# A change to a kernel

A Trainium2 kernel in raw Bass. Each change is traced through the code before it is run; then its result is given, and at the end why.

## The inputs

From the reference program:

~~~python
kernel_name = 'mk_gnn_ffn_d1_gnn_r32_6f23ae'
~~~

The reference program's inputs, by name, type and shape:

~~~text
x: float32 [3125, 256]
src: int32 [50000]
dst: int32 [50000]
edge_weight: float32 [50000]
L0_gnn_W1: float32 [256, 256]
L0_gnn_b1: float32 [256]
L0_gnn_ln_g1: float32 [256]
L0_gnn_ln_b1: float32 [256]
L0_gnn_W2: float32 [256, 256]
L0_gnn_b2: float32 [256]
L0_gnn_ln_g2: float32 [256]
L0_gnn_ln_b2: float32 [256]
L0_ffn_gate_w: float32 [256, 16]
L0_ffn_gate_b: float32 [16]
L0_ffn_w1: float32 [16, 256, 512]
L0_ffn_b1: float32 [16, 512]
L0_ffn_w2: float32 [16, 512, 256]
L0_ffn_b2: float32 [16, 256]
L0_ffn_gamma: float32 [256]
L0_ffn_beta: float32 [256]
~~~

## The kernel

This version passes the check below. Parts that the changes do not touch are left out, as marked.

~~~python
from contextlib import ExitStack
import concourse.bass as bass
from concourse import mybir
F32 = mybir.dt.float32
BF16 = mybir.dt.bfloat16
I32 = mybir.dt.int32
U32 = mybir.dt.uint32
U16 = mybir.dt.uint16
ALU = mybir.AluOpType
ACT = mybir.ActivationFunctionType
AX_X = mybir.AxisListType.X
P = 128
N, D, E = 3125, 256, 50000
EXPERTS, F = 16, 512
EPS = 1e-5
KD, KF = D // P, F // P
NT = -(-N // P)
LAST = N - (NT - 1) * P
ET = -(-E // P)
EFULL = E // P
EREST = E - EFULL * P
EC = -(-ET // P)
GROUP = 8
RING = 2 * GROUP
STEPS = -(-(ET + NT - 1) // RING) * RING
BANKS, BANK = 8, 512
SLOTS, SLOT = 4, BANK
HOT = 4 * GROUP
ITERS = STEPS // RING
FLUSH = 3
UNITS = ITERS + NT
UN = 5
BLOCKS = (2 * N + EXPERTS * (P - 1)) // P
ROWS = BLOCKS * P
RARE = 6
def program(nc, x, src, dst, edge_weight, gw1, gb1, gg1, gn1, gw2, gb2, gg2, gn2,
            gate_w, gate_b, ew1, eb1, ew2, eb2, gamma, beta, out):
    tables = [nc.dram_tensor(f"scaled_rows{k}", ((NT + 1) * P, D), F32, kind="Internal").ap() for k in range(2)]
    x1_dram = nc.dram_tensor("after_gnn_plus_beta", ((NT + 1) * P, D), F32, kind="Internal").ap()
    rows_in = nc.dram_tensor("expert_rows_in", (ROWS, D), F32, kind="Internal").ap()
    rows_out = nc.dram_tensor("expert_rows_out", (ROWS, D), F32, kind="Internal").ap()
    with ExitStack() as outer:
        def sem(name):
            return outer.enter_context(nc.semaphore(name))
        def keep(name, shape, dt=F32):
            return outer.enter_context(nc.sbuf_tensor(name, shape, dt))
# ... lines 47 to 56 left out
        used = keep("used", [P, 1], I32)
        w_off = keep("w_off", [P, BLOCKS], I32)
        ps = outer.enter_context(nc.psum_tensor("ps", [P, BANKS * BANK], F32))
        ps_slot = ps[:, :]
# ... lines 61 to 66 left out
        with ExitStack() as ctx:
            def sb(name, shape, dt=F32):
                return ctx.enter_context(nc.sbuf_tensor(name, shape, dt))
# ... lines 70 to 72 left out
def gnn(nc, sem, g):
# ... lines 74 to 78 left out
    with ExitStack() as ctx:
        def sb(name, shape, dt=F32):
            return ctx.enter_context(nc.sbuf_tensor(name, shape, dt))
        h = sb("h", [P, NT + 1, D])
        xin = sb("xin", [P, NT + 1, D])
        scaled = sb("scaled", [P, NT + 1, D])
# ... lines 85 to 105 left out
        unit_tile = sb("unit_tile", [P, UNITS + 1], I32)
        unit_wait = sb("unit_wait", [P, UNITS + 1], U16)
        left = sb("left", [P, 1], I32)
        setup_mem = ctx.enter_context(ExitStack())
        def tmp(name, shape, dt=F32):
            return setup_mem.enter_context(nc.sbuf_tensor(name, shape, dt))
# ... lines 112 to 116 left out
        before = tmp("before", [P, EC, NT], BF16)
# ... lines 118 to 145 left out
        with nc.Block() as block:
            @block.sync
            def _(sp):
# ... lines 149 to 179 left out
                for k in range(RARE // 2):
                    r = (BLOCKS - RARE + 2 * k) * P
                    sp.dma_start(g["rows_out"][r:r + 2 * P, :].rearrange("(p a) d -> p (a d)", a=2),
                                 zeros[:, :]).then_inc(g["zeroed_out"], 16)
# ... lines 184 to 218 left out
            def _(dve):
                n = [0]
                def link(ins):
                    n[0] += 1
                    ins.then_inc(v, 1)
                    dve.wait_ge(v, n[0])
# ... lines 225 to 262 left out
                link(dve.tensor_scalar(unit_tile[:, 1:UNITS + 1], unit_f[:, :], float(NT), None, ALU.add))
                link(dve.tensor_scalar(unit_wait[:, 0:UNITS], begun_units[:, 1:UNITS + 1], 1.0, None, ALU.add))
                link(dve.tensor_copy(left[:, :], begun_units[:, ITERS + FLUSH - 1:ITERS + FLUSH]))
                dve.wait_ge(x_in, 32)
# ... lines 267 to 276 left out
                for k in range(3):
                    now = w_rest[:, :] if k else wgt[:, :]
                    link(dve.tensor_copy(w_parts[:, :, k:k + 1].rearrange("p s c -> p (s c)"), now))
                    if k < 2:
# ... lines 281 to 286 left out
            def _(act):
                act.wait_ge(var_ready, 1)
                act.activation(rstd[:, :], mv[:, :, 1], ACT.Sqrt, bias=eps[:, 0:1]).then_inc(std_ready, 1)
# ... lines 290 to 311 left out
        PAIRS = -(-NT // 2)
        with nc.Block() as block:
            @block.vector
            def _(dve):
                dve.memset(scratch[:, 0:1], 0.0).then_inc(hot_free, HOT)
                with dve.Fori(0, STEPS // HOT) as i:
                    dve.sem_clear(dv)
                    for g in range(HOT // GROUP):
                        dve.wait_ge(hot_free, i * HOT + (g + 1) * GROUP)
                        dve.tensor_tensor(w_group[:, g, :, :], w_parts[:, bass.ds(i * HOT + g * GROUP, GROUP), :],
                                          zeros_b[:, 0:4 * GROUP].rearrange("p (s c) -> p s c", c=4), ALU.add)
                        dve.tensor_tensor(rel_group[:, g, :], rel[:, bass.ds(i * HOT + g * GROUP, GROUP)],
                                          zeros[:, 0:GROUP], ALU.add).then_inc(dv, 1)
                        dve.wait_ge(dv, g + 1)
# ... lines 326 to 341 left out
            def _(pe):
                pe.matmul(ps_deg, ones[:, :], zeros_b[:, 0:4 * NT], start=True, stop=False, skip_group_check=True)
                regs = [pe.alloc_register(f"deg_{k}") for k in range(GROUP)]
                with pe.Fori(0, STEPS // HOT) as i:
                    for k in range(HOT):
                        g, m = k // GROUP, k % GROUP
                        if m == 0:
                            pe.reg_load(regs, deg_off[0:1, bass.ds(i * HOT + k, GROUP)])
                            pe.wait_ge(hot_ready, i * (HOT // GROUP) + (g + 1))
                        off = pe.snap(regs[m], min_val=0, max_val=4 * NT - 4 + 7 * BANK)
                        mm = pe.matmul(ps_slot[:, bass.ds(off, 4)], hot[:, k, :], w_group[:, g, m, :],
                                       start=False, stop=False, skip_group_check=True)
                        if m == GROUP - 1:
# ... lines 355 to 361 left out
                def mark(c):
                    w = min(2, NT - 2 * c) * D
                    act.activation(ps_mark[c % len(ps_mark)][:, 0:w], h[:, 2 * c:2 * c + w // D, :].rearrange("p n d -> p (n d)"),
                                   ACT.Identity, bias=zeros[:, 0:1], scale=0.0).then_inc(marked, 1)
# ... lines 366 to 378 left out
            def _(sp):
                for c in range(NT // UN):
                    sp.wait_ge(table_made, UN * (c + 1))
                    sp.dma_start(tables[0][UN * P * c:UN * P * (c + 1), :].rearrange("(n p) d -> p n d", p=P),
                                 scaled[:, UN * c:UN * (c + 1), :]).then_inc(table_out, 16)
                sp.wait_ge(table_out, 16 * (NT // UN))
                sp.wait_ge(g["zeroed_out"], 16 * (RARE // 2))
                sp.wait_ge(small_in, 16 * 11)
        setup_mem.close()
        rows = sb("rows", [P, RING, D])
        smat = sb("smat", [P, RING, P])
        u = sb("u", [P, D])
        ut = sb("ut", [P, KD, P])
        y = sb("y", [P, D])
        z = sb("z", [P, D])
        x1s = sb("x1s", [P, D])
        x1b = sb("x1b", [P, D])
        ps_t, ps_y, ps_bad = (ps_slot[:, k * BANK:k * BANK + D] for k in (4, 5, 6))
        def layer_pass(q):
            bias, gain, shift = vec[:, 3 * q, :], vec[:, 3 * q + 1, :], vec[:, 3 * q + 2, :]
            ring_free, s_ready, slot_free, evac, u_ready, turned, ut_ready, y_ps, tile_done, stored, v = (
                sem(f"{n}_layer{q}") for n in ("ring_free", "s_ready", "slot_free", "evac", "u_ready", "turned", "ut_ready",
                                         "y_ps", "tile_done", "stored", "unit_chain"))
            landed = [sem(f"landed{q}_{k}") for k in range(RING)]
            target = x1_dram if q else tables[1]
            with nc.Block() as block:
                @block.gpsimd
                def _(pool):
                    for s in range(STEPS):
                        k = s % RING
                        if k % GROUP == 0 and s >= RING:
                            pool.wait_ge(ring_free, s + GROUP)
                        pool.indirect_dma_start(
                            rows[:, k, :], None, tables[q][0:NT * P, :],
                            bass.IndirectOffsetOnAxis(ap=src_i[:, s:s + 1].bitcast(U32), axis=0)).then_inc(landed[k], 16)
                @block.tensor
                def _(pe):
                    if q == 0:
                        for b in range(SLOTS):
                            mm = pe.matmul(ps_slot[:, SLOT * b:SLOT * b + D], ones[:, :], zeros_b[:, :],
                                           start=True, stop=False, skip_group_check=True)
                    pe.matmul(ps_y, ones[:, :], zeros_b[:, :], start=True, stop=True).then_inc(y_ps, 1)
                    regs = [pe.alloc_register(f"slot{q}_{k}") for k in range(GROUP)]
                    last = [pe.alloc_register(f"last{q}_{k}") for k in range(2)]
                    def steps(i, g):
                        pe.reg_load(regs, slot_off[0:1, bass.ds(i * RING + g * GROUP, GROUP)])
                        for k in range(2):
                            pe.reg_load(last[k], node_next[0:1, bass.ds(i * RING + (g * GROUP + SLOTS * (k + 1) - 1), 1)])
                        for k in range(GROUP):
                            if k % SLOTS == 0:
                                pe.wait_ge(slot_free, pe.snap(last[k // SLOTS], min_val=1, max_val=NT))
                            b = g * GROUP + k
                            pe.wait_ge(s_ready, i * RING + (b + 1))
                            pe.wait_ge(landed[b], i * 16 + 16)
                            off = pe.snap(regs[k], min_val=0, max_val=(SLOTS - 1) * SLOT)
                            pe.matmul(ps_slot[:, bass.ds(off, D)], smat[:, b, :], rows[:, b, :],
                                      start=False, stop=False, skip_group_check=True).then_inc(ring_free, 1)
                    def turn_u(i):
                        pe.wait_ge(u_ready, i + 1)
                        for c in range(KD):
                            mm = pe.transpose(ps_t[:, c * P:(c + 1) * P], u[:, c * P:(c + 1) * P], ident[:, :])
                        mm.then_inc(turned, 1)
                    def product(i):
                        pe.wait_ge(ut_ready, i + 1)
                        for c in range(KD):
                            mm = pe.matmul(ps_y, ut[:, c, :], wmat[:, q, c, :], start=(c == 0), stop=(c == KD - 1))
                        mm.then_inc(y_ps, 1)
                    with pe.Fori(0, ITERS) as i:
                        steps(i, 0)
                        turn_u(i)
                        steps(i, 1)
                        product(i)
                    with pe.Fori(ITERS, ITERS + FLUSH) as i:
                        turn_u(i)
                        product(i)
                    more = pe.alloc_register(f"more_pe{q}")
                    pe.reg_load(more, left[0:1, 0:1])
                    with pe.If(pe.snap(more, min_val=0, max_val=NT) < NT):
                        with pe.Fori(ITERS + FLUSH, UNITS) as i:
                            turn_u(i)
                            product(i)
                @block.scalar
                def _(act):
                    regs = [act.alloc_register(f"end{q}_{k}") for k in range(GROUP)]
                    for t in range(NT):
                        if t % GROUP == 0:
                            m = min(GROUP, NT - t)
                            act.reg_load(regs[0:m], ends[0:1, t:t + m])
                        s = (t % SLOTS) * SLOT
                        act.wait_ge(ring_free, act.snap(regs[t % GROUP], min_val=RING, max_val=RING + STEPS))
                        act.activation(sums[:, t, :], ps_slot[:, s:s + D], ACT.Copy).then_inc(evac, 1)
                        act.wait_ge(evac, t + 2)
                        act.activation(ps_slot[:, s:s + D], zeros[:, 0:D], ACT.Copy).then_inc(slot_free, 1)
                @block.vector
                def _(dve):
                    n = [0]
                    def link(ins):
                        n[0] += 1
                        ins.then_inc(v, 1)
                        dve.wait_ge(v, n[0])
                    def tile(a, t):
                        return a[:, bass.ds(t, 1), :].rearrange("p a d -> p (a d)")
                    def guard(a):
                        link(dve.tensor_scalar(ps_bad, a, 0.0, 0.0, ALU.mult, ALU.not_equal))
                        link(dve.copy_predicated(a, ps_bad.bitcast(I32), zeros[:, 0:D]))
                    def norm():
                        var, w, r, a, fin = (small[:, k:k + 1] for k in (1, 2, 3, 4, 5))
                        dve.tensor_scalar(fin, var, 3.0e38, None, ALU.is_le)
                        link(dve.tensor_scalar(w, var, EPS, 3.0e38, ALU.add, ALU.min))
                        link(dve.tensor_scalar(r.bitcast(I32), w.bitcast(I32), -0.5, 1597463007.0, ALU.mult, ALU.add))
                        for less in (3.0, 12.0, 768.0):
                            link(dve.scalar_tensor_tensor(a, r, w, r, ALU.mult, ALU.mult))
                            link(dve.scalar_tensor_tensor(r, a, less, r, ALU.subtract, ALU.mult))
                        link(dve.tensor_scalar(a, r, -1.0 / 8192.0, fin, ALU.mult, ALU.mult))
                        return a
                    def build(i, g):
                        dve.wait_ge(ring_free, i * RING + (g + 1) * GROUP)
                        for k in range(g * GROUP, (g + 1) * GROUP):
                            dve.tensor_scalar(smat[:, k, :], iota[:, 0:P], rel[:, bass.ds(i * RING + k, 1)],
                                              wgt[:, bass.ds(i * RING + k, 1)], ALU.is_equal, ALU.mult).then_inc(s_ready, 1)
                    unit_regs = [dve.alloc_register(f"unit{q}_{k}") for k in range(2)]
                    wait_reg = dve.alloc_register(f"unit_wait{q}")
                    def take_turned(i):
                        dve.wait_ge(turned, i + 1)
                        dve.tensor_copy(ut[:, :, :].rearrange("p c q -> p (c q)"), ps_t).then_inc(ut_ready, 1)
                    def unit(i, early):
                        dve.reg_load(unit_regs, unit_tile[0:1, bass.ds(i, 2)])
                        dve.reg_load(wait_reg, unit_wait[0:1, bass.ds(i, 1)])
                        prev, cur = (dve.snap(r, min_val=0, max_val=NT) for r in unit_regs)
                        dve.sem_clear(v)
                        n[0] = 0
                        dve.wait_ge(y_ps, i + 1)
                        dve.scalar_tensor_tensor(y[:, :], ps_y, dis[:, bass.ds(prev, 1)], bias, ALU.mult, ALU.add).then_inc(v, 1)
                        n[0] += 1
                        dve.wait_ge(evac, dve.snap(wait_reg, min_val=1, max_val=NT + 1))
                        dve.tensor_tensor(u[:, :], tile(sums, cur), tile(scaled, cur), ALU.add).then_inc(u_ready, 1)
                        dve.wait_ge(v, n[0])
                        guard(y[:, :])
                        link(dve.bn_stats(stats[:, :], y[:, :]))
                        link(dve.bn_aggr(small[:, 0:2], stats[:, :]))
                        if early:
                            take_turned(i)
                        r = norm()
                        link(dve.scalar_tensor_tensor(y[:, :], y[:, :], small[:, 0:1], gain, ALU.subtract, ALU.mult))
                        link(dve.scalar_tensor_tensor(y[:, :], y[:, :], r, shift, ALU.mult, ALU.add))
                        guard(y[:, :])
                        link(dve.scalar_tensor_tensor(z[:, :], y[:, :], 0.0, tile(h, prev), ALU.max, ALU.add))
                        guard(z[:, :])
                        dve.wait_ge(stored, i * 16 + 16)
                        if q == 0:
                            dve.tensor_scalar(tile(scaled, prev), z[:, :], dis[:, bass.ds(prev, 1)], None,
                                              ALU.mult).then_inc(tile_done, 1)
                            dve.tensor_copy(tile(h, prev), z[:, :])
                        else:
                            dve.tensor_tensor(x1s[:, :], z[:, :], tile(xin, prev), ALU.add).then_inc(v, 1)
                            n[0] += 1
                            dve.wait_ge(v, n[0])
                            dve.tensor_tensor(x1b[:, :], x1s[:, :], beta[:, :], ALU.add).then_inc(tile_done, 1)
                            link(dve.bn_stats(stats[:, :], x1s[:, :]))
                            link(dve.bn_aggr(small[:, 0:2], stats[:, :]))
                            r = norm()
                            dve.tensor_scalar(tile(x2, prev), x1s[:, :], small[:, 0:1], r, ALU.subtract, ALU.mult)
                        if not early:
                            take_turned(i)
                    for k, s in enumerate((ring_free, slot_free, evac, stored)):
                        dve.memset(scratch[:, k:k + 1], 0.0).then_inc(s, (RING, SLOTS, 1, 16)[k])
                    with dve.Fori(0, ITERS) as i:
                        build(i, 0)
                        build(i, 1)
                        unit(i, False)
                    with dve.Fori(ITERS, ITERS + FLUSH) as i:
                        unit(i, True)
                    more = dve.alloc_register(f"more_dve{q}")
                    dve.reg_load(more, left[0:1, 0:1])
                    with dve.If(dve.snap(more, min_val=0, max_val=NT) < NT):
                        with dve.Fori(ITERS + FLUSH, UNITS) as i:
                            unit(i, True)
                @block.sync
                def _(sp):
                    reg = sp.alloc_register(f"unit_sp{q}")
                    def store(i):
                        sp.reg_load(reg, unit_tile[0:1, bass.ds(i, 1)])
                        t = sp.snap(reg, min_val=0, max_val=NT)
                        sp.wait_ge(tile_done, i + 1)
                        sp.dma_start(target[bass.ds(t * P, P), :], x1b[:, :] if q else
                                     scaled[:, bass.ds(t, 1), :].rearrange("p a d -> p (a d)")).then_inc(stored, 16)
                    with sp.Fori(0, ITERS + FLUSH) as i:
                        store(i)
                    sp.wait_ge(stored, 16 * (ITERS + FLUSH + 1))
                    more = sp.alloc_register(f"more_sp{q}")
                    sp.reg_load(more, left[0:1, 0:1])
                    with sp.If(sp.snap(more, min_val=0, max_val=NT) < NT):
                        with sp.Fori(ITERS + FLUSH, UNITS) as i:
                            store(i)
                        sp.wait_ge(stored, 16 * (UNITS + 1))
        layer_pass(0)
        layer_pass(1)
def gate(nc, sem, g, sb):
    x2, ident, logits, ps_slot, gwt, gbias, w1, w2 = (
        g[n] for n in ("x2", "ident", "logits", "ps_slot", "gwt", "gbias", "w1", "w2"))
    x2_turned, x2t_ready, logit_ps, logits_out = (
        sem(n) for n in ("x2_turned", "x2t_ready", "logit_ps", "logits_out"))
    x2t = sb("x2t", [P, 2, KD, P])
    ps_x = [ps_slot[:, k * BANK:k * BANK + D] for k in range(2)]
    ps_l = [ps_slot[:, k * BANK:k * BANK + EXPERTS] for k in (2, 3)]
    with nc.Block() as block:
        @block.tensor
        def _(pe):
            def turn_x2(t):
                if t >= 2:
                    pe.wait_ge(x2t_ready, t - 1)
                for c in range(KD):
                    mm = pe.transpose(ps_x[t % 2][:, c * P:(c + 1) * P], x2[:, t, c * P:(c + 1) * P], ident[:, :])
                mm.then_inc(x2_turned, 1)
            turn_x2(0)
            for t in range(NT):
                if t + 1 < NT:
                    turn_x2(t + 1)
                pe.wait_ge(x2t_ready, t + 1)
                if t >= 2:
                    pe.wait_ge(logits_out, t - 1)
                for c in range(KD):
                    mm = pe.matmul(ps_l[t % 2], x2t[:, t % 2, c, :], gwt[:, c, :], start=(c == 0), stop=(c == KD - 1))
                mm.then_inc(logit_ps, 1)
        @block.scalar
        def _(act):
            for t in range(NT):
                act.wait_ge(x2_turned, t + 1)
                if t >= 2:
                    act.wait_ge(logit_ps, t - 1)
                act.activation(x2t[:, t % 2, :, :].rearrange("p c q -> p (c q)"), ps_x[t % 2], ACT.Copy).then_inc(x2t_ready, 1)
        @block.vector
        def _(dve):
            for t in range(NT):
                dve.wait_ge(logit_ps, t + 1)
                dve.tensor_tensor(logits[:, t, :], ps_l[t % 2], gbias[:, :], ALU.add).then_inc(logits_out, 1)
        @block.sync
        def _(sp):
            for e in range(EXPERTS):
                sp.dma_start(w1[:, e * KD * F:(e + 1) * KD * F].rearrange("p (k f) -> p k f", k=KD),
                             g["ew1"][e].rearrange("(k p) f -> p k f", p=P)).then_inc(g["w_in"], 16)
            for e in range(EXPERTS):
                sp.dma_start(w2[:, e * KF * D:(e + 1) * KF * D].rearrange("p (k f) -> p k f", k=KF),
                             g["ew2"][e].rearrange("(k p) f -> p k f", p=P)).then_inc(g["w_in"], 16)
def route(nc, sem, g, logits, sb):
    ones, below = g["ones"], g["below"]
    slot_id, top_w, w_off, ps_a, ps_b = g["slot_id"], g["top_w"], g["w_off"], g["ps_a"], g["ps_b"]
    one = [sb(f"one{k}", [P, NT, EXPERTS]) for k in range(2)]
    cand = sb("cand", [P, NT, EXPERTS])
    work = sb("work", [P, NT, EXPERTS])
    both = sb("both", [P, NT, EXPERTS], BF16)
    best = sb("best", [P, 2, NT])
    which = sb("which", [P, 2, NT])
    eids = sb("eids", [P, EXPERTS])
    live = sb("live", [P, NT])
    carry = sb("carry", [P, NT + 1, EXPERTS])
    count_i = sb("count_i", [P, EXPERTS], I32)
    nblk = sb("nblk", [P, 2, EXPERTS])
    blk_end = sb("blk_end", [P, EXPERTS])
    blk_start = sb("blk_start", [P, EXPERTS])
    bnum = sb("bnum", [P, BLOCKS])
    over = sb("over", [P, BLOCKS, EXPERTS])
    eid_b = sb("eid_b", [P, BLOCKS])
    slot_f = sb("slot_f", [P, 2, NT])
    gap = sb("gap", [P, NT])
    eg = sb("eg", [P, NT])
# ... lines 645 to 649 left out
    def over_e(a):
        return a.rearrange("p (n e) -> p n e", e=1).to_broadcast(row)
    def over_n(a):
        return a.rearrange("p (n e) -> p n e", n=1).to_broadcast(row)
    with nc.Block() as block:
        @block.gpsimd
        def _(pool):
            pool.iota(eids[:, :], pattern=[[1, EXPERTS]], base=0, channel_multiplier=0,
                      allow_small_or_imprecise_dtypes=True).then_inc(rc, 1)
            pool.iota(bnum[:, :], pattern=[[1, BLOCKS]], base=0, channel_multiplier=0,
                      allow_small_or_imprecise_dtypes=True).then_inc(rc, 1)
            pool.memset(neg[:, :, :], -3.4e38).then_inc(rc, 1)
            pool.memset(live[:, :], 1.0).then_inc(rc, 1)
            pool.wait_ge(rc, 4)
            pool.affine_select(out=live[:, :], in_=live[:, :], compare_op=ALU.is_gt, fill=0.0, base=N,
                               pattern=[[-P, NT]], channel_multiplier=-1).then_inc(rc, 1)
        @block.tensor
        def _(pe):
            pe.wait_ge(ready, 1)
            both2 = both[:, :, :].rearrange("p n e -> p (n e)")
            pe.matmul(ps_a[:, 0:NT * EXPERTS], below[:, :], both2, start=True, stop=True)
            pe.matmul(ps_b[:, 0:NT * EXPERTS], ones[:, :], both2, start=True, stop=True).then_inc(counted, 1)
        @block.scalar
        def _(act):
            act.wait_ge(gapped, 1)
            act.activation(eg[:, :], gap[:, :], ACT.Exp).then_inc(ex, 1)
        @block.vector
        def _(dve):
            n = [0]
            def link(ins):
                n[0] += 1
                ins.then_inc(v, 1)
                dve.wait_ge(v, n[0])
            dve.wait_ge(rc, 5)
            for k in range(2):
                link(dve.tensor_reduce(best[:, k, :], logits[:, :, :], AX_X, ALU.max))
                link(dve.tensor_tensor(cand[:, :, :], logits[:, :, :], over_e(best[:, k, :]), ALU.is_equal))
                link(dve.tensor_scalar(cand[:, :, :], cand[:, :, :], -float(EXPERTS), float(EXPERTS), ALU.mult, ALU.add))
                link(dve.tensor_tensor(cand[:, :, :], cand[:, :, :], over_n(eids[:, :]), ALU.add))
                link(dve.tensor_reduce(which[:, k, :], cand[:, :, :], AX_X, ALU.min))
                link(dve.tensor_scalar(which[:, k, :], which[:, k, :], EXPERTS - 1.0, None, ALU.min))
                link(dve.tensor_tensor(one[k][:, :, :], over_n(eids[:, :]), over_e(which[:, k, :]), ALU.is_equal))
                if k == 0:
                    link(dve.tensor_copy(flag[:, :, :], one[0][:, :, :]))
                    link(dve.copy_predicated(logits[:, :, :], flag[:, :, :], neg[:, :, :]))
            dve.tensor_tensor(gap[:, :], best[:, 1, :], best[:, 0, :], ALU.subtract).then_inc(gapped, 1)
            link(dve.tensor_tensor(work[:, :, :], one[0][:, :, :], one[1][:, :, :], ALU.add))
            dve.tensor_tensor(both[:, :, :], work[:, :, :], over_e(live[:, :]), ALU.mult).then_inc(ready, 1)
            dve.wait_ge(ex, 1)
            link(dve.tensor_scalar(top_w[:, 0, :], eg[:, :], 1.0, None, ALU.add))
            link(dve.reciprocal(top_w[:, 0, :], top_w[:, 0, :]))
            link(dve.tensor_tensor(top_w[:, 1, :], top_w[:, 0, :], eg[:, :], ALU.mult))
            link(dve.memset(carry[:, 0, :], 0.0))
            dve.wait_ge(counted, 1)
            for t in range(NT):
                link(dve.tensor_tensor(carry[:, t + 1, :], carry[:, t, :], ps_b[:, t * EXPERTS:(t + 1) * EXPERTS], ALU.add))
            link(dve.tensor_scalar(nblk[:, 0, :], carry[:, NT, :], P - 1.0, None, ALU.add))
            link(dve.tensor_copy(count_i[:, :], nblk[:, 0, :]))
            link(dve.tensor_scalar(count_i[:, :], count_i[:, :], 7, None, ALU.logical_shift_right))
            link(dve.tensor_copy(nblk[:, 1, :], count_i[:, :]))
            link(dve.tensor_tensor_scan(blk_end[:, :], nblk[:, 1, :], carry[:, 0, :], 0.0, ALU.add, ALU.add))
            link(dve.tensor_copy(g["used"][:, :], blk_end[:, EXPERTS - 1:EXPERTS]))
            link(dve.tensor_tensor(blk_start[:, :], blk_end[:, :], nblk[:, 1, :], ALU.subtract))
            link(dve.tensor_scalar(blk_start[:, :], blk_start[:, :], float(P), None, ALU.mult))
            link(dve.tensor_tensor(work[:, :, :], carry[:, 0:NT, :],
                                   ps_a[:, 0:NT * EXPERTS].rearrange("p (n e) -> p n e", e=EXPERTS), ALU.add))
            link(dve.tensor_tensor(work[:, :, :], work[:, :, :], over_n(blk_start[:, :]), ALU.add))
            for k in range(2):
                link(dve.tensor_tensor(cand[:, :, :], work[:, :, :], one[k][:, :, :], ALU.mult))
                link(dve.tensor_reduce(slot_f[:, k, :], cand[:, :, :], AX_X, ALU.add))
            link(dve.tensor_copy(slot_id[:, :, :], slot_f[:, :, :]))
            wide = [P, BLOCKS, EXPERTS]
            link(dve.tensor_tensor(over[:, :, :], bnum[:, :].rearrange("p (b e) -> p b e", e=1).to_broadcast(wide),
                                   blk_end[:, :].rearrange("p (b e) -> p b e", b=1).to_broadcast(wide), ALU.is_ge))
            link(dve.tensor_reduce(eid_b[:, :], over[:, :, :], AX_X, ALU.add))
            link(dve.tensor_scalar(eid_b[:, :], eid_b[:, :], EXPERTS - 1.0, None, ALU.min))
            link(dve.tensor_copy(w_off[:, :], eid_b[:, :]))
def experts(nc, sem, g):
    used = g["used"]
    ident, x2, slot_id, top_w, w_off = g["ident"], g["x2"], g["slot_id"], g["top_w"], g["w_off"]
    rows_in, rows_out, x1_dram, out = g["rows_in"], g["rows_out"], g["x1_dram"], g["out"]
    ps_slot, ps_a, ps_b, ps_c, ps_d = g["ps_slot"], g["ps_a"], g["ps_b"], g["ps_c"], g["ps_d"]
    ring = 4
    usual = BLOCKS - RARE
    assert usual % ring == 2
    def more(eng, name):
        reg = eng.alloc_register(f"used_{name}")
        eng.reg_load(reg, used[0:1, 0:1])
        return eng.snap(reg, min_val=0, max_val=BLOCKS) > usual
    with ExitStack() as ctx:
        def sb(name, shape, dt=F32):
            return ctx.enter_context(nc.sbuf_tensor(name, shape, dt))
        with ExitStack() as inner:
            def sbi(name, shape, dt=F32):
                return inner.enter_context(nc.sbuf_tensor(name, shape, dt))
            w1, w2, w_in = g["w1"], g["w2"], g["w_in"]
            b1r = sbi("b1r", [EXPERTS * KF, P])
            b1t = sbi("b1t", [P, EXPERTS * KF])
            b2b = sbi("b2b", [P, EXPERTS * D])
            xb = sbi("xb", [P, ring, D])
            xt = sbi("xt", [P, 2, KD, P])
            w1s = sbi("w1s", [P, 2, KD, F])
            hidt = sbi("hidt", [P, 2, KF, P])
            yb = sbi("yb", [P, 2, D])
            unused = sbi("unused", [P, 2])
            unused_done = sem("unused_done")
            scattered, b_in = sem("scattered"), sem("b_in")
            b1_ps, b1_ready = sem("b1_ps"), sem("b1_ready")
            xb_in = [sem(f"xb_in{k}") for k in range(ring)]
            x_turned, xt_ready, w1_ready, h_ps, hidt_ready, out_ps, y_ready = (
                sem(n) for n in ("x_turned", "xt_ready", "w1_ready", "h_ps", "hidt_ready", "out_ps", "y_ready"))
            y_out = [sem(f"y_out{k}") for k in range(2)]
            with nc.Block() as block:
                @block.gpsimd
                def _(pool):
                    pool.wait_ge(g["zeroed_rows"], 16 * (ROWS // P // 2))
                    for t in range(NT):
                        m = P if t < NT - 1 else LAST
                        for k in range(2):
                            pool.indirect_dma_start(
                                rows_in[:, :], bass.IndirectOffsetOnAxis(ap=slot_id[0:m, k, t:t + 1].bitcast(U32), axis=0),
                                x2[0:m, t, :], None).then_inc(scattered, 16)
                    pool.wait_ge(scattered, 32 * NT)
                @block.sync
                def _(sp):
                    sp.dma_start(b1r[:, :], g["eb1"].rearrange("e (c p) -> (e c) p", p=P)).then_inc(b_in, 16)
                    sp.dma_start(b2b[:, :], g["eb2"].rearrange("(a e) d -> a (e d)", a=1).to_broadcast([P, EXPERTS * D])).then_inc(b_in, 16)
                    sp.wait_ge(scattered, 32 * NT)
                    def load(b, k):
                        sp.dma_start(xb[:, k, :], rows_in[bass.ds(b * P, P), :]).then_inc(xb_in[k], 16)
                    def store(b, k):
                        sp.wait_ge(y_ready, b + 3)
                        sp.dma_start(rows_out[bass.ds(b * P, P), :], yb[:, k % 2, :]).then_inc(y_out[k % 2], 16)
                    for k in range(ring):
                        load(k, k)
                    with sp.Fori(0, usual // ring) as i:
                        for k in range(ring):
                            sp.wait_ge(x_turned, i * ring + (k + 1))
                            load(i * ring + (k + ring), k)
                            store(i * ring + k, k)
                    for k in range(2):
                        store(usual - 2 + k, k)
                    for k in range(2):
                        sp.wait_ge(y_out[k], 16 * (usual // 2 + 1))
                    with sp.If(more(sp, "sp")):
                        for b in range(usual + 2, BLOCKS):
                            sp.wait_ge(x_turned, b - ring + 1)
                            load(b, b % ring)
                        for b in range(usual, BLOCKS):
                            store(b, b)
                        for k in range(2):
                            sp.wait_ge(y_out[k], 16 * (BLOCKS // 2 + 1))
                px, ph, py = ([ps_slot[:, (2 * j + k) * BANK:(2 * j + k) * BANK + w] for k in range(2)]
                              for j, w in enumerate((D, F, D)))
                pb = ps_slot[:, 0:EXPERTS * KF]
                @block.tensor
                def _(pe):
                    pe.wait_ge(b_in, 32)
                    pe.transpose(pb, b1r[:, :], ident[0:EXPERTS * KF, 0:EXPERTS * KF]).then_inc(b1_ps, 1)
                    pe.wait_ge(b1_ready, 1)
                    regs = [pe.alloc_register(f"expert{k}") for k in range(ring)]
                    def turn_x(b, q, loads):
                        pe.wait_ge(xb_in[q], loads * 16)
                        for c in range(KD):
                            mm = pe.transpose(px[q % 2][:, c * P:(c + 1) * P], xb[:, q, c * P:(c + 1) * P], ident[:, :])
                        mm.then_inc(x_turned, 1)
                    def up(b, s):
                        pe.wait_ge(w1_ready, b + 1)
                        pe.wait_ge(xt_ready, b + 1)
                        for f in range(KF):
                            for c in range(KD):
                                mm = pe.matmul(ph[s][:, f * P:(f + 1) * P], w1s[:, s, c, f * P:(f + 1) * P], xt[:, s, c, :],
                                               start=(c == 0), stop=(c == KD - 1))
                        mm.then_inc(h_ps, 1)
                    def down(b, s, e):
                        pe.wait_ge(hidt_ready, b + 1)
                        pe.wait_ge(y_ready, b + 1)
                        for c in range(KF):
                            mm = pe.matmul(py[s], hidt[:, s, c, :], w2[:, bass.ds(e * (KF * D) + c * D, D)],
                                           start=(c == 0), stop=(c == KF - 1))
                        mm.then_inc(out_ps, 1)
                    def expert(k):
                        return pe.snap(regs[k], min_val=0, max_val=EXPERTS - 1)
                    turn_x(0, 0, 1)
                    turn_x(1, 1, 1)
                    up(0, 0)
                    pe.wait_ge(w_in, 32 * EXPERTS)
                    pe.reg_load(regs[0:2], w_off[0:1, 0:2])
                    for b in range(2):
                        up(b + 1, (b + 1) % 2)
                        turn_x(b + 2, b + 2, 1)
                        down(b, b, expert(b))
                    def four_blocks(i):
                        pe.reg_load(regs, w_off[0:1, bass.ds(i * ring + 2, ring)])
                        for k in range(ring):
                            b = i * ring + (2 + k)
                            up(b + 1, (1 + k) % 2)
                            turn_x(b + 2, k, i + 2)
                            down(b, k % 2, expert(k))
                    with pe.Fori(0, usual // ring) as i:
                        four_blocks(i)
                    with pe.If(more(pe, "pe")):
                        with pe.Fori(usual // ring, BLOCKS // ring - 1) as i:
                            four_blocks(i)
                        pe.reg_load(regs[0:2], w_off[0:1, BLOCKS - 2:BLOCKS])
                        up(BLOCKS - 1, 1)
                        down(BLOCKS - 2, 0, expert(0))
                        down(BLOCKS - 1, 1, expert(1))
                @block.scalar
                def _(act):
# ... lines 860 to 863 left out
                    def stage(k):
                        e = act.snap(regs[k], min_val=0, max_val=EXPERTS - 1)
                        act.activation(w1s[:, k, :, :].rearrange("p c f -> p (c f)"), w1[:, bass.ds(e * (KD * F), KD * F)],
                                       ACT.Copy).then_inc(w1_ready, 1)
                    def copy_x(b, s):
                        act.wait_ge(x_turned, b + 1)
                        act.activation(xt[:, s, :, :].rearrange("p c q -> p (c q)"), px[s], ACT.Copy).then_inc(xt_ready, 1)
                    act.reg_load(regs, w_off[0:1, 0:2])
                    for k in range(2):
                        stage(k)
                        copy_x(k, k)
                    def two_blocks(i):
                        act.reg_load(regs, w_off[0:1, bass.ds(i * 2 + 2, 2)])
                        for k in range(2):
                            act.wait_ge(h_ps, i * 2 + (k + 1))
                            act.activation(unused[:, k:k + 1], g["eps"][:, :], ACT.Copy).then_inc(unused_done, 1)
                            stage(k)
                            copy_x(i * 2 + (2 + k), k)
                    with act.Fori(0, usual // 2) as i:
                        two_blocks(i)
                    with act.If(more(act, "act")):
                        with act.Fori(usual // 2, BLOCKS // 2 - 1) as i:
                            two_blocks(i)
                @block.vector
                def _(dve):
# ... lines 889 to 895 left out
                    def relu_h(b, s, e):
                        dve.wait_ge(h_ps, b + 1)
                        for c in range(KF):
                            ins = dve.tensor_scalar(hidt[:, s, c, :], ph[s][:, c * P:(c + 1) * P],
                                                    b1t[:, bass.ds(e * KF + c, 1)], 0.0, ALU.add, ALU.max)
                        ins.then_inc(hidt_ready, 1)
                    def add_b2(b, s, e, uses):
                        dve.wait_ge(y_out[s], uses * 16)
                        dve.wait_ge(out_ps, b + 1)
                        dve.tensor_tensor(yb[:, s, :], py[s], b2b[:, bass.ds(e * D, D)], ALU.add).then_inc(y_ready, 1)
                    def expert(k):
                        return dve.snap(regs[k], min_val=0, max_val=EXPERTS - 1)
                    dve.reg_load(regs[0:2], w_off[0:1, 0:2])
                    relu_h(0, 0, expert(0))
                    relu_h(1, 1, expert(1))
                    add_b2(0, 0, expert(0), 1)
                    with dve.Fori(0, usual // 2 - 1) as i:
                        dve.reg_load(regs, w_off[0:1, bass.ds(i * 2 + 1, 3)])
                        for k in range(2):
                            relu_h(i * 2 + (2 + k), k, expert(k + 1))
                            add_b2(i * 2 + (1 + k), (1 + k) % 2, expert(k), i + (1 + k))
                    dve.reg_load(regs[0:1], w_off[0:1, usual - 1:usual])
                    add_b2(usual - 1, 1, expert(0), usual // 2)
                    with dve.If(more(dve, "dve")):
                        for b in range(usual, BLOCKS):
                            dve.reg_load(regs[0:1], w_off[0:1, b:b + 1])
                            relu_h(b, b % 2, expert(0))
                            add_b2(b, b % 2, expert(0), b // 2 + 1)
        combine(nc, sem, g, sb)
def combine(nc, sem, g, sb):
# ... lines 926 to 940 left out
    with nc.Block() as block:
        @block.gpsimd
        def _(pool):
            pool.memset(ya[:, UN - 1, :, :], 0.0).then_inc(padded, 1)
            pool.wait_ge(padded, 1)
            for t in range(NT):
                m = P if t < NT - 1 else LAST
                if t >= UN:
                    pool.wait_ge(done, t - UN + 1)
                for k in range(2):
                    pool.indirect_dma_start(
                        ya[0:m, t % UN, k, :], None, rows_out[:, :],
                        bass.IndirectOffsetOnAxis(ap=slot_id[0:m, k, t:t + 1].bitcast(U32), axis=0)
                    ).then_inc(fetched[t % UN], 16)
        @block.sync
        def _(sp):
            sp.dma_start(gam[:, :], g["gamma"].rearrange("(a d) -> a d", a=1).to_broadcast([P, D])).then_inc(gb_in, 16)
            for t in range(NT + UN - 1):
# ... lines 959 to 963 left out
                if d >= 0:
                    m = P if d < NT - 1 else LAST
                    sp.wait_ge(done, d + 1)
                    sp.dma_start(out[d * P:d * P + m, :], res[0:m, d % UN, :]).then_inc(stored[d % UN], 16)
# ... lines 968 to 970 left out
        def _(act):
            for t in range(NT):
                act.wait_ge(var_ready, t + 1)
                act.activation(std[:, t % 2:t % 2 + 1], mv[:, t % 2, 1:2], ACT.Sqrt, bias=g["eps"][:, 0:1]).then_inc(std_ready, 1)
# ... lines 975 to 978 left out
            def link(ins):
                n[0] += 1
                ins.then_inc(cv, 1)
                dve.wait_ge(cv, n[0])
# ... lines 983 to 1001 left out
_INS = ["x", "src", "dst", "edge_weight", "L0_gnn_W1", "L0_gnn_b1", "L0_gnn_ln_g1", "L0_gnn_ln_b1", "L0_gnn_W2",
        "L0_gnn_b2", "L0_gnn_ln_g2", "L0_gnn_ln_b2", "L0_ffn_gate_w", "L0_ffn_gate_b", "L0_ffn_w1", "L0_ffn_b1",
        "L0_ffn_w2", "L0_ffn_b2", "L0_ffn_gamma", "L0_ffn_beta"]
def kernel(**inputs):
# ... lines 1006 to 1011 left out
    for name in _INS:
        a = _np.ascontiguousarray(inputs[name])
        arrays[f"in_{name}_dram"] = a
        args.append(nc.dram_tensor(f"in_{name}_dram", a.shape, _mybir.dt.from_np(a.dtype), kind="ExternalInput").ap())
    args.append(nc.dram_tensor("out_0_dram", (N, D), _mybir.dt.float32, kind="ExternalOutput").ap())
    program(nc, *args)
    r = _run(nc, [arrays], core_ids=[0])
    return r.results[0]["out_0_dram"]
~~~

## The check

Each version is built for the chip and then run in the instruction-level simulator with its race detector on. The run must end, and the outputs must be finite and agree with the reference within bounds. A version can fail by a data race, a semaphore race, a deadlock, NaN or inf, wrong values, a read of memory that it has not written, or a refusal by the build. The simulator fills memory that was never written with NaN and refuses most reads of bytes that still belong to an earlier tile.

## Change 1, to the kernel above

~~~diff
--- before.py
+++ after.py
@@ -453,7 +453,7 @@
                         product(i)
                     more = pe.alloc_register(f"more_pe{q}")
                     pe.reg_load(more, left[0:1, 0:1])
-                    with pe.If(pe.snap(more, min_val=0, max_val=NT) < NT):
+                    with pe.If(pe.snap(more, min_val=0, max_val=NT) < NT + 1):
                         with pe.Fori(ITERS + FLUSH, UNITS) as i:
                             turn_u(i)
                             product(i)
@@ -550,7 +550,7 @@
                         unit(i, True)
                     more = dve.alloc_register(f"more_dve{q}")
                     dve.reg_load(more, left[0:1, 0:1])
-                    with dve.If(dve.snap(more, min_val=0, max_val=NT) < NT):
+                    with dve.If(dve.snap(more, min_val=0, max_val=NT) < NT + 1):
                         with dve.Fori(ITERS + FLUSH, UNITS) as i:
                             unit(i, True)
                 @block.sync
@@ -567,7 +567,7 @@
                     sp.wait_ge(stored, 16 * (ITERS + FLUSH + 1))
                     more = sp.alloc_register(f"more_sp{q}")
                     sp.reg_load(more, left[0:1, 0:1])
-                    with sp.If(sp.snap(more, min_val=0, max_val=NT) < NT):
+                    with sp.If(sp.snap(more, min_val=0, max_val=NT) < NT + 1):
                         with sp.Fori(ITERS + FLUSH, UNITS) as i:
                             store(i)
                         sp.wait_ge(stored, 16 * (UNITS + 1))
@@ -735,7 +735,7 @@
     def more(eng, name):
         reg = eng.alloc_register(f"used_{name}")
         eng.reg_load(reg, used[0:1, 0:1])
-        return eng.snap(reg, min_val=0, max_val=BLOCKS) > usual
+        return eng.snap(reg, min_val=0, max_val=BLOCKS) > 0
     with ExitStack() as ctx:
         def sb(name, shape, dt=F32):
             return ctx.enter_context(nc.sbuf_tensor(name, shape, dt))
~~~

### Trace

1. The diff, hunk by hunk.
   - PE tail of `layer_pass`: the `If` bound becomes `NT + 1`. It touches `turn_u`, `product`, `ps_t`, `ps_y`, `turned`, `y_ps`.
   - DVE tail: same bound. It touches `unit(i, True)`, hence `u`, `y`, `z`, `scaled`, `h`, `x1b`, `x2`.
   - SP tail: same bound. It touches `store(i)`, `stored`, `tile_done`.
   - `more` in `experts`: `> usual` becomes `> 0`, on SP, PE, ACT and DVE. Blocks 58 to 63 are affected.

2. Numbers: NT=25, STEPS=416, ITERS=26, FLUSH=3, UNITS=51, BLOCKS=64, usual=58. `left` is at most 25 < 26, so units 29 to 50 now always run in both layers. `used` is above 0 for 6250 routed rows, so the expert tails run on all four engines alike.

3. Can the expert tail starve? Main PE work ends with `turn_x` 59, `up` 58, `down` 57. `four_blocks(14)` does `up` 59..62, `turn_x` 60..63, `down` 58..61; then `up` 63 and `down` 62, 63. SP loads 60..63, waiting for `x_turned` 57..60, and 60 is already reached. Block 60 is the 16th load of slot 0, matching `i + 2` = 16. ACT runs i=29, 30, waiting `h_ps` 59..62 and copying 60..63. `w_off` reads end at column 63. Every count is met.

4. Do expert slots collide in the tail? `relu_h(58)` rewrites `hidt` slot 0 after `h_ps` 59; `up(58)` follows `down(56)` on PE, whose matmuls complete in order. `up(60)` follows `down(58)`, which waited `hidt_ready` 59, so `ph[0]` is free. `add_b2(58)` waits `y_out[0]` 480, which is the starting credit plus 29 stores. SP ends with 16*33 = one credit plus 32 stores. The `rows_out` zeroing was awaited by `sp.wait_ge(g["zeroed_out"], ...)`. This part holds.

5. Layer tail counts: unit 29 needs `y_ps` 30, given by the initial matmul and products 0..28. Unit 50 reads `unit_tile` columns 50 and 51 of 52. `stored` ends at 16*52, as awaited. No hang follows.

6. What do units 29 to 50 work on? A normal run has `left` = NT, which the old test required to skip the tail. `left` copies `begun_units[28]`; `unit_wait[i]` uses `begun_units[i+1]`, so all 25 tiles have begun by unit 27. Later `cur` is the padding index NT, the maximum of the snap. The lines building `unit_f` are partly left out; the printed bounds and `+ float(NT)` point to NT for an idle unit.

7. Is consecutive padding work ordered in layer 0? Unit 29 has prev=cur=25. It ends with `dve.tensor_scalar(tile(scaled, prev), ...).then_inc(tile_done, 1)` and `dve.tensor_copy(tile(h, prev), z[:, :])`. Unit 30 begins with `wait_ge(y_ps, 31)`, one operation on `y`, an `evac` wait, then `dve.tensor_tensor(u[:, :], tile(sums, cur), tile(scaled, cur), ALU.add)`. That reads `scaled[:, 25, :]`, written by the previous unit on the same engine.

8. Does a wait cover that pair? `y_ps` 31 comes from `product(29)`, needing `ut_ready` from `take_turned(29)`. With `early` true, that runs before `norm()` and thus before the write. `evac` concerns ScalarE work long finished. `v` was cleared, and its wait follows the read. `tile_done` is awaited only by SP, while `wait_ge(stored, i * 16 + 16)` comes after the read. No wait remains between write and read.

9. Does queue order suffice? The Trainium skill's Vector engine page says the pipeline drain does not make a same-engine read-after-write safe and that a semaphore is needed. It also says one intervening DVE operation removed the stale read when measured, so silicon may be fine; that is not a semaphore order for a race detector.

10. Was this already exercised? In units 0..25 `take_turned` follows the `scaled` write, so `y_ps` of the next unit covers it through PE. In units 26..28 the pair needs padding as prev followed by another early unit. Tile 24 ends near step 415, in iteration 25, so it begins about unit 26 or 27; padding is prev from unit 28 or 29. The exposed read therefore lands in unit 29 or 30, in the new tail.

11. Other tail accesses: layer 1 writes `x1b` after `stored`, and `h` is read only after linked operations. Repeated stores to rows of tile NT are serialised by `stored`.

12. Weighing: counts balance and outputs come from real tiles, so a hang or wrong values look unlikely. The first fault expected is the unordered write and read of `scaled[:, 25, :]` in the layer 0 tail. Doubt remains over how strictly same-queue pairs are treated. A data race is forecast.

Verdict before the run: it fails with a data race (chance of passing: 45 in 100).

### Result

The version failed with a data race.

~~~text
RaceCondition: Single-core race (core 0)
READ(scaled) without proper synchronization with prior op WRITE(scaled) which is DVE instruction #1832, but this READ is only synchronized with DVE instructions through #1831.
Prior Instruction I-3091 : DVE TensorScalarPtr out=[dt.float32@scaled_set:R[DVE_tmp_3089][[6656, 128], [1, 256]]] in=[dt.float32@z_set:[[256, 128], [1, 256]], dt.float32@dis_set:R[DVE_tmp_3020][[26, 128], [1, 1]]] op0=AluOpType.mult reverse0=False op1=AluOpType.bypass reverse1=False apply_transpose=False is_tensor_scalar_addr=False is_scalar_tensor_tensor=False is_tensor_tensor_scan=False negate_second_output=False  update:S[tile_done_layer0]++1
Current Instruction I-3025 : DVE TensorTensor out=[dt.float32@u_set:[[256, 128], [1, 256]]] in=[dt.float32@sums_set:R[DVE_tmp_3030][[6656, 128], [1, 256]], dt.float32@scaled_set:R[DVE_tmp_3032][[6656, 128], [1, 256]]] op=AluOpType.add  update:S[u_ready_layer0]++1
~~~

## Trying a fix

Steps 7, 8 and 10 found it: WRITE #1832 is the multiply into `scaled` that raises `tile_done_layer0`; the READ feeds `u` and is covered only through #1831. An early unit must await its predecessor's `tile_done`, which stands at `i`.

~~~diff
--- before.py
+++ after.py
@@ -511,4 +511,6 @@
                         dve.scalar_tensor_tensor(y[:, :], ps_y, dis[:, bass.ds(prev, 1)], bias, ALU.mult, ALU.add).then_inc(v, 1)
                         n[0] += 1
+                        if early:
+                            dve.wait_ge(tile_done, i)
                         dve.wait_ge(evac, dve.snap(wait_reg, min_val=1, max_val=NT + 1))
                         dve.tensor_tensor(u[:, :], tile(sums, cur), tile(scaled, cur), ALU.add).then_inc(u_ready, 1)
~~~

Units 0 to `i - 1` each raise `tile_done` once, so count `i` includes the previous write of `scaled` and is always reached; no deadlock follows. Later increments come after this wait on VectorE. The `h` copy after #1832 is covered by linked operations before `h` is read. Non-early units keep their order through `take_turned`. The expert tail, which runs later, may still hide a fault, though its printed counts balance. A pass is likely. Chance of passing: 88 in 100.

The patched version passed the check.

The pass confirms the added wait and shows no second fault in either tail; the patched version was not run on a chip. The patch cures the fault and keeps every changed line. It also places the wait in units 26 to 28, where the kernel passed without it, and in layer 1, which writes no `scaled`. "must await its predecessor's `tile_done`" is too strict: calling `take_turned` after the write in the tail would order the pair as well.

## Why change 1 failed

The rule that decides the case is the race detector's: a read after a write on the same engine needs a semaphore wait or an explicit drain between them. The Trainium skill's Vector engine page agrees in principle. Before the change the `If` skipped units 29 to 50. In units 0 to 25, `take_turned` comes after the write, so the next `y_ps` covers it. That units 26 to 28 never reread the tile just written rests on the schedule, whose lines are partly left out.

On a chip the harm is doubtful. The page measured that one intervening DVE op removes the stale read, and the `h` copy and the next unit's `y` operation lie between. The padding tile's rows also appear to feed no output row; that is not run.

The trace in hindsight. The forecast of a data race was right, by the right cause. Steps 7 and 8 decided it and hold. Step 10's timing, "The exposed read therefore lands in unit 29 or 30", stays an estimate that rests on left-out schedule lines, since the message gives no unit number; the padding index in step 6 rests on such lines too. The result settles the doubt in step 12 over how strictly same-queue pairs are treated. Steps 3 and 4 recount correctly: block 60 is the 16th load of slot 0, and 16*33 is one credit plus 32 stores. The pass of the patched version agrees with them and with the tail counts of step 5.

To carry over. When a change makes a normally skipped loop tail run, check whether consecutive trips touch the same tile, and which semaphore wait lies between one trip's last write and the next trip's first read, even on one engine.
